# A change to a kernel

A Trainium2 kernel in raw Bass. Each change is traced through the code before it is run; then its result is given, and at the end why.

## The inputs

The reference program's inputs, by name, type and shape:

~~~text
x: float32 [4, 512, 128]
ctx_1024: float32 [4, 32, 128]
mask_BxSxS2_bf1: bool [4, 512, 32]
mask_BxS2_bf1: bool [4, 32]
mask_BxS2_ff1: float32 [4, 32]
L0_xattn_qkv_w: float32 [384, 128]
L0_xattn_qkv_b: float32 [384]
L0_xattn_sa_out_w: float32 [128, 128]
L0_xattn_sa_out_b: float32 [128]
L0_xattn_in_proj_w: float32 [384, 128]
L0_xattn_in_proj_b: float32 [384]
L0_xattn_mha_out_w: float32 [128, 128]
L0_xattn_mha_out_b: float32 [128]
L0_xattn_lin1_w: float32 [512, 128]
L0_xattn_lin1_b: float32 [512]
L0_xattn_lin2_w: float32 [128, 512]
L0_xattn_lin2_b: float32 [128]
L0_xattn_ln1_g: float32 [128]
L0_xattn_ln1_b: float32 [128]
L0_xattn_ln2_g: float32 [128]
L0_xattn_ln2_b: float32 [128]
L0_xattn_ln3_g: float32 [128]
L0_xattn_ln3_b: float32 [128]
L0_ffn_w_switch: float32 [128, 8]
L0_ffn_b_switch: float32 [8]
L0_ffn_w1: float32 [8, 128, 512]
L0_ffn_b1: float32 [8, 512]
L0_ffn_w2: float32 [8, 512, 128]
L0_ffn_b2: float32 [8, 128]
L1_xattn_Wq: float32 [128, 128]
L1_xattn_Wkv: float32 [128, 256]
L1_xattn_Wo: float32 [128, 128]
L1_ffn_slot_query: float32 [1, 16, 128]
L1_ffn_d_Wq: float32 [128, 128]
L1_ffn_d_Wk: float32 [128, 128]
L1_ffn_d_Wv: float32 [128, 128]
L1_ffn_d_Wo: float32 [128, 128]
L1_ffn_d_bq: float32 [128]
L1_ffn_d_bk: float32 [128]
L1_ffn_d_bv: float32 [128]
L1_ffn_d_bo: float32 [128]
L1_ffn_c_Wq: float32 [128, 128]
L1_ffn_c_Wk: float32 [128, 128]
L1_ffn_c_Wv: float32 [128, 128]
L1_ffn_c_Wo: float32 [128, 128]
L1_ffn_c_bq: float32 [128]
L1_ffn_c_bk: float32 [128]
L1_ffn_c_bv: float32 [128]
L1_ffn_c_bo: float32 [128]
L1_ffn_e_ln_g: float32 [16, 128]
L1_ffn_e_ln_b: float32 [16, 128]
L1_ffn_e_W1: float32 [16, 128, 512]
L1_ffn_e_b1: float32 [16, 512]
L1_ffn_e_Wg: float32 [16, 128, 512]
L1_ffn_e_bg: float32 [16, 512]
L1_ffn_e_W2: float32 [16, 512, 128]
L1_ffn_e_b2: float32 [16, 128]
L2_xattn_Wq: float32 [64, 128]
L2_xattn_Wk: float32 [64, 128]
L2_xattn_Wv: float32 [64, 128]
L2_xattn_Wout: float32 [128, 64]
L2_ffn_w_g: float32 [128, 8]
L2_ffn_c_fc: float32 [8, 128, 512]
L2_ffn_c_proj: float32 [8, 512, 128]
L3_xattn_wq: float32 [128, 128]
L3_xattn_bq: float32 [128]
L3_xattn_wk: float32 [128, 128]
L3_xattn_bk: float32 [128]
L3_xattn_wv: float32 [128, 128]
L3_xattn_bv: float32 [128]
L3_xattn_wo: float32 [128, 128]
L3_xattn_bo: float32 [128]
L3_ffn_router_w: float32 [8, 128]
L3_ffn_w1: float32 [8, 128, 256]
L3_ffn_b1: float32 [8, 256]
L3_ffn_w2: float32 [8, 256, 128]
L3_ffn_b2: float32 [8, 128]
~~~

## The kernel

This version passes the check below. Parts that the changes do not touch are left out, as marked.

~~~python
from contextlib import ExitStack
import numpy as np
import concourse.bass as bass
from concourse import mybir
ALU = mybir.AluOpType
ACT = mybir.ActivationFunctionType
AX = mybir.AxisListType
F32 = mybir.dt.float32
BF16 = mybir.dt.bfloat16
F32R = mybir.dt.float32r
U8 = mybir.dt.uint8
U32 = mybir.dt.uint32
P = 128
B = 4
S = 512
D = 128
NK = 32
C = S // P
E = 8
# ... lines 20 to 27 left out
ATT = {
# ... lines 29 to 45 left out
def attention(n):
    a = ATT[n]
    return ([("score", n, u) for u in range(a["nu"])] + [("maxima", n)]
            + [("prob", n, g) for g in range(0, a["G"], a["at_once"])] + [("mix", n), ("turn", "mix" + n, D, None, None)])
# ... lines 50 to 64 left out
SEQ2 = [("project", "CBq"), *attention("CB"), ("out", "CBo"),
        ("stats", "out", "x"), ("scale", "xn"), ("turn", "xn", D, None, None), *folded("L2"),
        ("stats", "out2", "x"), ("scale", "xs"), ("turn", "xs", D, None, None), ("router", "wr2"),
        ("choose", "m2"), ("count", "m2"), ("place", "m2")]
SEQ3 = [("sum",), ("stats", "m2", "x"), ("scale", "xn"), ("turn", "xn", D, None, "L3"), ("project", "L3q"), *attention("L3"),
# ... lines 70 to 75 stand in the diff
BUSY_RETURN = 40
EB_IN = 16 * (B + 2)
SENT = 16 * (2 * B * C + 2)
# ... lines 79 to 84 left out
MIX_TURN = {q[3:]: i for i, q in enumerate(ALL_TURNS) if q.startswith("mix")}
def tiles_of(k):
    return BY_TOKEN[ALL_TURNS[k][3:]] if ALL_TURNS[k].startswith("mix") else tuple(range(B))
# ... lines 88 to 171 left out
def build(nc, ins, out):
    ctx = ExitStack()
    with ctx:
# ... lines 175 to 179 left out
        def sem(name):
            return ctx.enter_context(nc.semaphore(name))
        x = sb("x", [P, B * C, D])
        r_ = sb("r", [P, B * C * (D + 1)])
# ... lines 184 to 188 left out
        xT = sb("xT", [P, B, S])
        qTR = under("qTR", [P, B, S])
        qT = sb("qT", [P, B, S])
        bigR = under("bigR", [P, 4, B, S])
        rank_hot = under("rank_hot", [P, B * C, P], BF16)
        big = sb("big", [P, 4, B, S])
# ... lines 195 to 207 left out
        moe_r = under("moe_r", [P, E, 1024])
        moe_w = sb("moe_w", [P, E, 1024])
        RING = 5
        SLOT_BUFS = 12
        ring_r = under("ring_r", [P, RING, 3 * 512])
# ... lines 213 to 218 left out
        kvR = under("kvR", [P, B, ATT["L3"]["R"]])
# ... lines 220 to 233 left out
        KR["L3"] = kvR
# ... lines 235 to 239 left out
        rz = sb("rz", [P, S])
        ring_flat = ring[:, :, :].rearrange("p a b -> p (a b)")
        w3 = moe_w[:, 0:E // 2, :].rearrange("p a (c n) -> p (a c) n", c=2)
        w1_high = {"m2": ring_r[:, :, :].rearrange("p a b -> p (a b)")[:, 0:E * 512].rearrange("p (e n) -> p e n", e=E),
# ... lines 244 to 249 stand in the diff
        rep = sb("rep", [P, B, P])
        vr = sb("vr", [P, B, D])
        st = sb("st", [P, B * C, 6])
# ... lines 253 to 258 left out
        kf_t = xT[:, 0, 0:2 * B * NK]
# ... lines 260 to 276 left out
        gate = sb("gate", [P, B * C, E])
# ... lines 278 to 283 left out
        rank = sb("rank", [P, B * C])
        dest_f = sb("dest_f", [P, 2, 5])
        dest = sb("dest", [P, 2 * E * 5], U32)
# ... lines 287 to 292 stand in the diff
        dm = sb("dm", [P, B, 2])
        dsum = sb("dsum", [P, B, 2])
# ... lines 295 to 301 left out
        flat = big[:, :, :, :].rearrange("p a b n -> p (a b n)")
# ... lines 303 to 310 left out
        xg_high = bigR[:, :, :, :].rearrange("p a b n -> p (a b n)")[:, 1290:2570].rearrange("p (g n) -> p g n", g=2)
# ... lines 312 to 315 left out
        ysb = qT[:, :, :].rearrange("p a b -> p (a b)")[:, 0:1280].rearrange("p (g n) -> p g n", g=2)
        row_d = nc.dram_tensor("row0", (B * S, D), F32, kind="Internal").ap()
# ... lines 318 to 323 stand in the diff
        ld_w2 = sem("ld_w2")
        ld_c = sem("ld_c")
# ... lines 326 to 342 left out
        ld_x = tile_sems("ld_x")
        back = tile_sems("back")
# ... lines 345 to 352 left out
        s_mm, s_max = tile_sems("s_mm"), tile_sems("s_max")
        m_turned, mT_ready = sem("m_turned"), sem("mT_ready")
# ... lines 355 to 361 stand in the diff
        dq_mm, qblk_ready, dv_mm, dv_sb, da_mm, att_ready = (
            sem(n) for n in ("dq_mm", "qblk_ready", "dv_mm", "dv_sb", "da_mm", "att_ready"))
        dmax, dnorm, dp_mm, dp_sb = (tile_sems(n) for n in ("dmax", "dnorm", "dp_mm", "dp_sb"))
        nm_ready, tok_act = sem("nm_ready"), sem("tok_act")
        kb_ready, kr_ready, b3_in, split = sem("kb_ready"), sem("kr_ready"), sem("b3_in"), sem("split")
        x_high, x_low, low_ready = sem("x_high"), sem("x_low"), sem("low_ready")
        x3_dve, x3_gain = sem("x3_dve"), sem("x3_gain")
# ... lines 369 to 374 stand in the diff
            lo, hi = COL_AT[name]
            return col[:, lo + i:lo + i + (n or 1)]
# ... lines 377 to 380 left out
        ident = K("ident")
        def bc(ap, shape, axes):
            for i in axes:
                ap = ap.unsqueeze(i)
            return ap.to_broadcast(shape)
        units0 = {"m0": 0, "whole": 4 * E, "m2": 4 * E + C * B}
        done0 = {"m0": 0, "whole": E, "m2": E + B}
        cols = lambda c: slice(P * c, P * c + P)
# ... lines 389 to 407 left out
        PLACED = {"m0": dict(cap=CAP0, eg=2, ranks=1, whole=0), "m2": dict(cap=CAP2, eg=1, ranks=2, whole=1)}
        for a in PLACED.values():
            a["nb"] = a["cap"] // P
            a["n"] = E - a["whole"]
            a["steps"] = a["cap"] // P
            a["groups"] = a["n"] // a["eg"]
# ... lines 414 to 419 stand in the diff
            return big[:, 2:4, t, :].rearrange("p g (c n) -> p g c n", c=C)[:, :, c, :]
        def moe_load(sp, name, w, F, done):
# ... lines 422 to 427 left out
        def diagonal(j):
            if j < 24:
                return ring_flat[:, E * 512 + B * D + P * j:E * 512 + B * D + P * (j + 1)]
            return kr_w[:, S + P * (j - 24):S + P * (j - 23)] if j < 28 else rz[:, P * (j - 28):P * (j - 27)]
        def stores(name, experts):
            before = 0 if name == "m0" else 16 * PLACED["m0"]["nb"] * E // 2
            return before + 16 * PLACED[name]["nb"] * experts
        @block.sync
        def _(sp):
            for t in range(B):
                sp.dma_start(x[:, C * t:C * t + C, :], ins["x"][t].rearrange("(c p) d -> p c d", p=P)).then_inc(ld_x[t], 16)
            sp.dma_start(row[:, 0:ROW_1], ins["row"][:, 0:ROW_1].to_broadcast([P, ROW_1])).then_inc(ld_r0, 16)
            sp.dma_start(sq[:, SQ_AT["L0q"][0]:SQ_AT["L0o"][1]], ins["sq"][:, SQ_AT["L0q"][0]:SQ_AT["L0o"][1]]).then_inc(ld_w, 16)
            sp.dma_start(row[:, ROW_1:], ins["row"][:, ROW_1:].to_broadcast([P, ROW_N - ROW_1])).then_inc(ld_r, 16)
# ... lines 442 to 453 left out
            sp.dma_start(mask2[:, :, :], ins["mask2"].to_broadcast([P, B * NK]).rearrange("p (b k) -> p b k", b=B)).then_inc(ld_s, 16)
            sp.dma_start(mask3[:, :, :], ins["mask3"].to_broadcast([P, B * NK]).rearrange("p (b k) -> p b k", b=B)).then_inc(ld_s, 16)
# ... lines 456 to 470 left out
            def rows_away():
                for t in range(B):
                    sp.wait_ge(tok_ready, 4 * ROW_TURN + t + 1)
                    sp.wait_ge(tok_act, 4 * ROW_SCALE + t + 1)
                    sp.dma_start(row_d[t * S:(t + 1) * S, :].rearrange("(c p) d -> p c d", p=P), xn[:, C * t:C * t + C, :]).then_inc(rows_eb_out, 16)
            def placed_traffic(name, k):
# ... lines 477 to 480 left out
                for g in range(a["groups"] if name == "m2" else 0):
                    if g >= 2:
                        sp.wait_ge(gT_s, g0 + g - 1)
                    rows = slice((a["whole"] + g) * a["gb"] * P, (a["whole"] + g + 1) * a["gb"] * P)
                    sp.dma_start(xg[:, g % 2, 0:a["gb"] * (D + 1)].rearrange("p (b d) -> p b d", d=D + 1),
                                 tok_d[name][rows, :].rearrange("(p b) d -> p b d", p=P)).then_inc(g_ld[g % 2], 16)
                for i in range(2):
                    sp.wait_ge(gy_st[i], stores(name, (a["n"] + 1 - i) // 2))
                for t in range(B):
                    if name == "m0":
                        sp.dma_start(yg0[:, C * t:C * t + C, :], res_d[name][t * S:(t + 1) * S, :].rearrange("(c p) d -> p c d", p=P)).then_inc(back[t], 16)
                    else:
                        sp.dma_start(yg[:, t, :, :, :].rearrange("p k c d -> p (k c) d"),
                                     res_d[name][2 * t * S:2 * (t + 1) * S, :].rearrange("(p a) d -> p a d", p=P)).then_inc(back[t], 16)
# ... lines 495 to 500 left out
            sp.wait_ge(att_ready, B)
# ... lines 502 to 505 left out
                slot_load(q)
            sp.wait_ge(ey_use, EY_ALL)
# ... lines 508 to 515 stand in the diff
        def _(pe):
            mm = nc.tensor.matmul
            n = dict(turn=0, proj=0, smax=0, att=0, blk=0, g=0, h=0, normed=0, after_average=0, mix=0)
# ... lines 519 to 522 left out
            def turn(src, width, affine, fold):
                k = n["turn"]
                n["turn"] += 1
                mixes = src.startswith("mix")
# ... lines 527 to 544 left out
            def project(name):
# ... lines 546 to 548 left out
                width = w.shape[1]
                def stage(t):
                    pe.wait_ge(xT_ready, turns(k, t))
                    mm(ps[2 * t + 1][0:width, :], w, xT[:, t, :], start=True, stop=True).then_inc(proj_mm, 1)
                return stage
            def out_tokens(name):
                w = wout[name]
                width = w.shape[0]
# ... lines 557 to 568 left out
            def up(f):
                k, blk = n["turn"] - 1, n["blk"]
                n["blk"] += 1
                def stage(t):
# ... lines 573 to 577 left out
                    mm(ps[2 * t + 1 - f % 2][:, :], W("L0l1")[:, cols(f)], xT[:, t, :], start=True, stop=True).then_inc(blk_mm[t], 1)
# ... lines 579 to 618 left out
            def prob(name, g0):
# ... lines 620 to 623 left out
                rows = PD // a["G"]
# ... lines 625 to 638 left out
            def mix(name):
# ... lines 640 to 646 left out
                def stage(t):
                    pe.wait_ge(kv_ready, KV[name] + 1)
                    pe.wait_ge(blk_sb[t], blk)
                    if t in BY_TOKEN[name]:
                        for c in range(C):
# ... lines 652 to 654 left out
                            if c % 2:
                                last.then_inc((z_mm, av_mm)[c // 2], 1)
# ... lines 657 to 660 left out
                    last.then_inc(z_mm, 1)
# ... lines 662 to 759 left out
            def fuse():
                def stage(t):
                    if t == 0:
# ... lines 763 to 765 left out
                        mm(ps[7][:, D:2 * D], V("L0bv").to_broadcast([P, P]), W("L0so"), start=True, stop=True).then_inc(fuse_mm, 1)
# ... lines 767 to 774 left out
            def sum_fetched():
                def stage(t):
                    pe.wait_ge(back[t], 16 * 2)
# ... lines 778 to 782 left out
            make = dict(sum=sum_fetched, turn=turn, project=project, fuse=fuse, keys=keys, out=out_tokens, up=up, down=down, score=score, maxima=maxima, prob=prob,
                        mix=mix, fscore=fscore, fsoft=fsoft, fout=fout, router=router, values=values, dscore=dscore, dturn=dturn,
# ... lines 785 to 799 left out
            def fold_weights():
# ... lines 801 to 804 left out
                low, high = slice(0, 64), slice(64, P)
# ... lines 806 to 832 left out
            def whole_expert(loaded):
                pe.wait_ge(loaded, 32 * E)
                pe.wait_ge(split, 8)
                def hidden(t):
                    pe.wait_ge(low_ready, t + 1)
                    for f in range(4):
                        if t >= 1:
                            pe.wait_ge(h_act, n["h"] - 3)
# ... lines 841 to 844 left out
                def results(t, units):
                    pe.wait_ge(h_act, units)
# ... lines 847 to 858 left out
            def placed(name, k, loaded, bias, prepares):
# ... lines 860 to 875 left out
                g0, h0 = n["g"], n["h"]
                pe.wait_ge(loaded, 32 * E)
                if name == "m2":
                    pe.wait_ge(split, 8)
# ... lines 880 to 887 left out
                        last = nc.tensor.transpose(ps[b // 4][:, cols(b % 4)], xg[:, g % 2, b * (D + 1):b * (D + 1) + D] if name == "m2" else xg0[:, g * gb + b, :], ident)
                    last.then_inc(gT_m, 1)
                    n["g"] += 1
                def hidden(i, between=None):
# ... lines 892 to 896 left out
                    for f in range(4):
# ... lines 898 to 901 left out
                        for j in range(a["pieces"]):
                            u = n["h"] - h0
                            if u >= 4:
                                pe.wait_ge(h_act, n["h"] - 3)
                            tokens = slice(at + j * N, at + (j + 1) * N)
                            if name == "m2":
                                high, low = w1_high[name][:, e, cols(f)], w1_low[name][:, e, cols(f)]
# ... lines 909 to 918 left out
                def results(i, units, blocks=range(nb)):
                    e = i + a["whole"]
                    pe.wait_ge(h_act, units)
                    for b in blocks:
# ... lines 923 to 929 left out
                        if bias is not None:
                            last = mm(o, ident[0:E, e:e + 1].to_broadcast([E, P]), bias[:, :], start=False, stop=True)
# ... lines 932 to 936 left out
                early = a["n"] - 2 if name == "m2" else a["n"]
# ... lines 938 to 946 left out
            def mix_product(e, t, f, bank):
                product(bank, w1_high["m3"][:, e, cols(f)], w1_low["m3"][:, e, cols(f)], qTR[:, t, :], xnR[:, t, :])
                n["h"] += 1
            mix_units = []
            def first():
                def stage(t):
# ... lines 953 to 959 stand in the diff
                return stage
            make["first"] = first
            def mixture(w, F, loaded, bias):
                FC = F // P
                units = list(mix_units)
                def hidden(i):
                    e, t = divmod(i, B)
                    for f in range(FC):
# ... lines 968 to 984 stand in the diff
                    pe.wait_ge(y_used, 3)
                    nc.tensor.transpose(ps[6][:, 0:P], gate[:, :, :].rearrange("p a b -> p (a b)"), ident).then_inc(gT_mm, 1)
                def bias_rows(tiles):
                    pe.wait_ge(gT_sb, 1)
                    for t in tiles:
                        if t != 1:
                            pe.wait_ge(y_used, (4, 0, 5, 6)[t])
                        mine = slice(C * E * t, C * E * (t + 1))
                        mm(ps[7 - t % 2][:, :], gateT[mine, :], bias[mine, :, :].rearrange("p c d -> p (c d)"),
                           start=True, stop=True).then_inc(gb_mm, 1)
                pe.wait_ge(loaded, 32 * E)
# ... lines 996 to 1002 stand in the diff
                        bias_rows((2, 3))
                    outputs(i)
                    if i == B - 1:
# ... lines 1006 to 1011 stand in the diff
                pe.wait_ge(slot_rows, 1)
                nc.tensor.transpose(ps[1][:, 0:P], hrow, ident).then_inc(slot_mm, 1)
# ... lines 1014 to 1020 left out
                for i in range(2 * SE):
                    k, gated, j = i // 8, i // 4 % 2, i % 4
                    e = 4 * k + j
                    last = mm(ps[3 + gated][quad(j), :], hTm[:, quad(e)], unit(i), start=k == 0, stop=k == QK - 1)
                    if i == 2 * SE - 1:
                        last.then_inc(slot_mm, 1)
                    elif i % 3 == 2:
                        last.then_inc(ey_use, 1)
                pe.wait_ge(slot_rows, 3)
                for f in range(4):
                    last = nc.tensor.transpose(ps[6][:, cols(f)], uu[:, cols(f)], ident)
# ... lines 1032 to 1041 left out
                nc.tensor.transpose(ps[7][:, 0:P], orow[:, :], ident).then_inc(slot_mm, 1)
# ... lines 1043 to 1046 left out
            pe.wait_ge(back[0], 16)
# ... lines 1048 to 1056 left out
        def _(act):
            A = nc.scalar.activation
            n = dict(turn=0, proj=0, blk=0, h=0, moe=0, norm=0, scale=0, smax=0, soft=0)
            def turn(src, width, affine, fold):
                k = n["turn"]
                n["turn"] += 1
                def stage(t):
# ... lines 1064 to 1066 left out
                    if affine:
                        A(xT[:, t, :], ps[2 * t][:, :], ACT.Identity, bias=V("b" + affine), scale=V("g" + affine)).then_inc(xT_ready, 1)
                    elif src == "soft":
                        A(big[:, 0, t, 256:256 + P * width], ps[2 * t][:, 0:P * width], ACT.Identity).then_inc(xT_ready, 1)
                    else:
                        A(xT[:, t, :], ps[2 * t][:, :], ACT.Identity).then_inc(xT_ready, 1)
                        if k == LAST_TURN:
                            A(qTR[:, t, :], ps[2 * t][:, :], ACT.Identity).then_inc(x_high, 1)
                return stage
            def project(name):
# ... lines 1077 to 1079 left out
                def stage(t):
                    act.wait_ge(proj_mm, 4 * k + t + 1)
                    A(qT[:, t, :], ps[2 * t + 1][:, :], ACT.Identity, bias=V(bias) if bias else 0.0).then_inc(proj_ready, 1)
# ... lines 1083 to 1086 left out
            def prob(name, g0):
# ... lines 1088 to 1091 left out
                def stage(t):
# ... lines 1093 to 1095 left out
                    for g in range(g0, g0 + m):
                        act.wait_ge(blk_mm[t], blk + g - g0 + 1)
                        A(big[0:RB, g, t, :], ps[2 * t + 1 - g % 2][0:RB, :], ACT.Exp, bias=bias, scale=a["scale"]).then_inc(blk_sb[t], 1)
                return stage
            def fsoft(name):
                smax, f = n["smax"], n["soft"]
                n["soft"] += 1
                def stage(t):
                    act.wait_ge(s_max[t], smax)
                    A(soft(name, t), soft(name, t), ACT.Exp, scale=ATT[name]["scale"]).then_inc(f_exp, 1)
# ... lines 1106 to 1108 left out
            def up(f):
                blk = n["blk"]
                n["blk"] += 1
                def stage(t):
                    act.wait_ge(blk_mm[t], blk + 1)
                    A(big[:, f, t, :], ps[2 * t + 1 - f % 2][:, :], ACT.Relu, bias=V("L0bl1", f)).then_inc(blk_sb[t], 1)
# ... lines 1115 to 1123 left out
            def dturn(g):
                def stage(t):
                    act.wait_ge(dp_mm[t], g + 1)
                    A(big[:, 2 + g, t, :], ps[2 * t + 1 - g][:, :], ACT.Identity).then_inc(dp_sb[t], 1)
# ... lines 1128 to 1142 left out
            def round_keys(name):
                a = ATT[name]
                act.wait_ge(kb_ready, KV[name] + 1)
                A(KR[name][0:a["PD"], :, :], KB[name][0:a["PD"], :, :], ACT.Identity).then_inc(kr_ready, 1)
# ... lines 1147 to 1153 left out
            def chances():
                act.wait_ge(gate_e, n["moe"] + 1)
                A(ga[:, :, :], ga[:, :, :], ACT.Exp).then_inc(gate_ep, 1)
                n["moe"] += 1
            def whole_high():
                for t in range(B):
                    act.wait_ge(xT_ready, turns(WHOLE_TURN, t))
                    A(qTR[:, t, :], xT[:, t, :], ACT.Identity).then_inc(x_high, 1)
            def whole_expert(fn):
                for t in range(B):
                    if t >= 2:
                        act.wait_ge(gy_mm, done0["whole"] + t - 1)
                    for f in range(4):
                        act.wait_ge(h_mm, n["h"] + 1)
                        A(hid[:, t % 2, f, 0:S], ps[2 + f][:, :], fn).then_inc(h_act, 1)
                        n["h"] += 1
            def placed(name, k, fn, bias):
                a = PLACED[name]
                for i in range(a["n"]):
                    e = i + a["whole"]
                    if name == "m2" and i == 2:
                        round_keys("L3")
                    if i >= 2 or name == "m2":
                        act.wait_ge(gy_mm, done0[name] + (a["steps"] * (i - 1) if i else -1))
                    for f in range(4):
                        for j in range(a["pieces"]):
                            u = n["h"] - units0[name]
                            act.wait_ge(h_mm, n["h"] + 1)
                            A(hid[:, i % 2, f, j * a["N"]:(j + 1) * a["N"]], ps[2 + u % 4][:, 0:a["N"]], fn,
                              bias=V(bias, e * 4 + f) if bias else 0.0).then_inc(h_act, 1)
                            n["h"] += 1
            def mix_unit(e, t, f):
                act.wait_ge(h_mm, n["h"] + 1)
                bank = ps[2 * t + f] if e == 0 else ps[(2 * (e * B + t) + f) % 6]
                A(big[:, 2 * (e % 2) + f, t, :], bank[:, :], ACT.Gelu, bias=V("m3b1", 2 * e + f)).then_inc(h_act, 1)
                n["h"] += 1
            def first():
                def stage(t):
                    for f in range(2):
                        mix_unit(0, t, f)
# ... lines 1194 to 1199 stand in the diff
                        A(gateT, ps[6][:, 0:P], ACT.Identity).then_inc(gT_sb, 1)
                    if i >= AHEAD:
# ... lines 1202 to 1207 stand in the diff
            act.wait_ge(minus_half, 1)
            A(early[:, :], half[:, 0:1], ACT.Identity)
            act.wait_ge(ld_c, 32)
# ... lines 1211 to 1214 left out
            A(eu, uu, ACT.Silu).then_inc(e_silu, 1)
            act.wait_ge(e_h, 2)
            A(eg, gg, ACT.Silu).then_inc(e_silu, 1)
# ... lines 1218 to 1222 left out
            placed("m2", 1, ACT.Gelu, None)
            wavefront(make, SEQ3)
            chances()
            mixture()
        @block.vector
        def _(dve):
            v = nc.vector
            n = dict(chain=0, out=0, smax=0, att=0, lg=0, norm=0, fold=0, two=0, mix=0, soft=0)
            nb = B * C
            def link(i):
                n["chain"] += 1
                i.then_inc(dve_chain, 1)
                dve.wait_ge(dve_chain, n["chain"])
            def chunks(t):
                return slice(C * t, C * t + C)
            def stats(added, dst):
# ... lines 1239 to 1243 left out
                def stage(t):
# ... lines 1245 to 1247 left out
                    if added == "out":
                        dve.wait_ge(out_mm, 4 * out_k + t + 1)
                        bank = ps[2 * t + 1]
# ... lines 1251 to 1269 left out
                    else:
                        dve.wait_ge(ld_x[t], 16)
# ... lines 1272 to 1316 left out
            def fscore(name):
                n["smax"] += 1
                smax, H = n["smax"], ATT[name]["H"]
                def stage(t):
# ... lines 1321 to 1326 left out
                    v.tensor_tensor(soft(name, t), soft(name, t), bc(top, [P, C, H, NK], [3]), ALU.subtract).then_inc(s_max[t], 1)
                return stage
            def fsoft(name):
                f, H = n["soft"], ATT[name]["H"]
                n["soft"] += 1
                def stage(t):
                    dve.wait_ge(f_exp, 4 * f + t + 1)
                    total = rs[:, chunks(t), 0:H]
                    link(v.tensor_reduce(total, soft(name, t), AX.X, ALU.add))
                    link(v.reciprocal(total, total))
                    v.tensor_tensor(soft(name, t), soft(name, t), bc(total, [P, C, H, NK], [3]), ALU.mult).then_inc(tok_ready, 1)
                return stage
            def mix(name):
# ... lines 1340 to 1344 left out
                def by_token(t):
                    if name == "L0":
                        dve.wait_ge(res_ready, 4 * (fold - 1) + t + 1)
                    for j in range(2):
                        dve.wait_ge((z_mm, av_mm)[j], 4 * k + t + 1)
# ... lines 1350 to 1357 left out
                def stage(t):
# ... lines 1359 to 1361 left out
                    dve.wait_ge(z_mm, 4 * k + t + 1)
# ... lines 1363 to 1366 left out
                    v.tensor_tensor(xT[:, t, :], ps[2 * t][:, :], rz[:, :], ALU.mult).then_inc(tok_ready, 1)
                return stage
            def router(name):
                k = n["lg"]
                n["lg"] += 1
                def stage(t):
# ... lines 1373 to 1376 left out
                    elif name == "wr3":
                        v.tensor_copy(lg[:, chunks(t), :], s_).then_inc(lg_read, 1)
# ... lines 1379 to 1381 left out
            def values():
                def stage(t):
                    dve.wait_ge(dv_mm, t + 1)
                    v.tensor_copy(r[:, chunks(t), :], ps[2 * t][:, :].rearrange("p (c d) -> p c d", c=C)).then_inc(dv_sb, 1)
# ... lines 1386 to 1394 left out
            def dturn(g):
                def stage(t):
                    dve.wait_ge(blk_sb[t], dblk0 + g + 1)
                    link(v.reciprocal(drs[:, t, g:g + 1], dsum[:, t, g:g + 1]))
                    v.tensor_scalar(big[:, g, t, :], big[:, g, t, :], drs[:, t, g:g + 1], None, ALU.mult).then_inc(dnorm[t], 1)
                return stage
            def daverage():
                def stage(t):
# ... lines 1403 to 1409 left out
                    v.tensor_scalar(a_, a_, V("Dbv"), None, ALU.add).then_inc(att_ready, 1)
# ... lines 1411 to 1454 left out
            def prepared(name):
# ... lines 1456 to 1468 left out
                RB, PD = a["RB"], a["PD"]
# ... lines 1470 to 1476 left out
            def fuse():
                def stage(t):
                    if t == 0:
                        dve.wait_ge(fuse_mm, 1)
                        v.tensor_tensor(W("L0v"), ps[7][:, 0:D], ident, ALU.add).then_inc(fused, 1)
# ... lines 1482 to 1537 left out
            def second_largest():
                v.scalar_tensor_tensor(out=lg2[:, :, :], in0=oh[:, 0:nb, :], scalar=-BIG, in1=lg[:, :, :],
                                       op0=ALU.mult, op1=ALU.add)
                v.tensor_tensor(ga[:, :, :], lg[:, :, :], bc(gm[:, :], [P, nb, E], [2]), ALU.subtract).then_inc(gate_e, 1)
                n["two"] += 1
            def whole_low_of(t):
                dve.wait_ge(x_high, t + 1)
                if t >= 2:
                    dve.wait_ge(h_mm, units0["whole"] + C * (t - 1))
                v.tensor_tensor(whole_low[:, t % 2, :], xT[:, t, :], qTR[:, t, :].bitcast(F32), ALU.subtract).then_inc(low_ready, 1)
            def whole_out(t):
                dve.wait_ge(gy_mm, done0["whole"] + t + 1)
                v.tensor_copy(whole_y[:, chunks(t), :], ps[6 + t % 2][:, :].rearrange("p (c d) -> p c d", c=C)).then_inc(gy_sb, 1)
            def evacuate(name, k):
# ... lines 1552 to 1554 left out
                def group(g):
                    dve.wait_ge(gT_m, g0 + g + 1)
                    if g >= 2:
                        dve.wait_ge(h_mm, units0[name] + 4 * a["pieces"] * eg * (g - 1))
# ... lines 1559 to 1575 left out
                for i_ in range(a["n"]):
# ... lines 1577 to 1579 left out
                    if name == "m2":
# ... lines 1581 to 1583 left out
                        for j in range(2 * nb * i_ // a["n"], 2 * nb * (i_ + 1) // a["n"]):
                            i = v.tensor_scalar(diagonal(j), ident, wgt[:, j:j + 1], None, ALU.mult)
# ... lines 1586 to 1597 left out
            def fetched(name, t):
                dve.wait_ge(back[t], 16)
# ... lines 1600 to 1603 left out
            def add_bias_rows():
                for t in range(B):
                    dve.wait_ge(gb_mm, t + 1)
# ... lines 1607 to 1624 stand in the diff
            slot_queries()
            v.tensor_scalar(drop[:, :], rank[:, :], float(CAP0), None, ALU.is_gt)
            v.tensor_scalar(wgt[:, 0:nb], rank[:, :], float(CAP0), None, ALU.is_le)
# ... lines 1628 to 1639 left out
            link(v.tensor_scalar(hrow, orow[:, :], mv[:, 0, 0:1], rstd[:, 0:1], ALU.subtract, ALU.mult))
# ... lines 1641 to 1643 left out
            dve.wait_ge(slot_zero, 1)
# ... lines 1645 to 1649 left out
            dve.wait_ge(e_silu, 2)
            v.tensor_tensor(uu, eu, eg, ALU.mult).then_inc(slot_rows, 1)
            dve.wait_ge(slot_mm, 4)
            dve.wait_ge(slot_zero, 2)
# ... lines 1654 to 1690 left out
            evacuate("m2", 1)
            v.tensor_tensor(b2_blocks, bc(b2m3[:, :], [P, C, D], [1]), bc(K("chunk"), [P, C, D], [2]), ALU.mult)
            wavefront(make, SEQ3, "mix")
# ... lines 1694 to 1705 left out
            link(v.tensor_tensor(lg2[:, :, :], lg2[:, :, :], ga[:, :, :], ALU.mult))
            link(v.tensor_reduce(gs[:, :], lg2[:, :, :], AX.X, ALU.add))
            link(v.tensor_scalar(gs[:, :], gs[:, :], 1e-9, None, ALU.add))
# ... lines 1709 to 1718 stand in the diff
            heads_in = keys_in.rearrange("p (b k) -> p b k", b=B)
            n = dict(norm=0, chain=0, turn=0, scale=0)
            residual = []
            def link(i):
                n["chain"] += 1
                i.then_inc(pool_chain, 1)
                pool.wait_ge(pool_chain, n["chain"])
            def rstd_of(rows, t, width, done):
                tt = slice(C * t, C * t + width)
                link(g_.tensor_scalar(rstd[0:rows, tt], mv[0:rows, tt, 1], EPS, None, ALU.add))
                g_.tensor_tensor(rstd[0:rows, tt], rstd[0:rows, tt], half[0:rows, 0:width], ALU.pow).then_inc(done, 1)
            def stats(added, dst):
                n["norm"] += 1
                k = n["norm"]
                def stage(t):
# ... lines 1734 to 1736 left out
                    g_.tensor_scalar(rstd[:, tt], mv[:, tt, 1], EPS, None, ALU.add).then_inc(pool_chain, 1)
                    g_.tensor_scalar(negmean[:, tt], mv[:, tt, 0], -1.0, None, ALU.mult)
                    pool.wait_ge(pool_chain, n["chain"])
                    g_.tensor_tensor(rstd[:, tt], rstd[:, tt], half[:, :], ALU.pow).then_inc(rstd_ready[t], 1)
                    pool.wait_ge(rstd_ready[t], k)
                    g_.tensor_tensor(negmean[:, tt], negmean[:, tt], rstd[:, tt], ALU.mult).then_inc(nm_ready, 1)
# ... lines 1743 to 1767 left out
            def gain():
                k = n["scale"] - 1
                def stage(t):
# ... lines 1771 to 1773 left out
                    g_.tensor_tensor(xn[:, tt, :], xn[:, tt, :], bc(ROW("g3"), [P, C, D], [1]), ALU.mult).then_inc(x3_gain, 1)
                return stage
            def up(f):
# ... lines 1777 to 1780 left out
                def stage(t):
                    tt = slice(C * t, C * t + C)
                    g_.tensor_tensor(x[:, tt, :], x[:, tt, :], bc(ROW("b3"), [P, C, D], [1]), ALU.add).then_inc(b3_in, 1)
                return stage
            def maxima(name):
                if name not in ("CB", "L3"):
                    return None
                mix, w, width, loaded = ("m2", moe_w, 512, ld_m2) if name == "CB" else ("m3", w3, 256, ld_m3)
                def stage(t):
                    if t == 0:
                        pool.wait_ge(loaded, 32 * E)
                    for e in (2 * t, 2 * t + 1):
# ... lines 1793 to 1798 stand in the diff
                    return None
                def stage(t):
                    pool.wait_ge(x_high, B + t + 1)
                    g_.tensor_tensor(xnR[:, t, :], xT[:, t, :], qTR[:, t, :].bitcast(F32), ALU.subtract).then_inc(x_low, 1)
                return stage
            def choose(name):
                def stage(t):
                    pool.wait_ge(oh_ready, t + 1)
                    tt = slice(C * t, C * t + C)
                    g_.tensor_tensor(named[:, tt, :, :], bc(oh[:, tt, :], [P, C, 2, E], [2]),
# ... lines 1809 to 1811 left out
            def gather():
                pool.wait_ge(rows_ready, 1)
                pool.wait_ge(rows_eb_out, 16 * B)
                for e in range(E):
                    g_.indirect_dma_start(out=xg0[:, e, :], out_offset=None, in_=row_d,
                                          in_offset=bass.IndirectOffsetOnAxis(ap=rows_at[:, e:e + 1], axis=0), bounds_check=B * S - 1,
# ... lines 1818 to 1852 left out
            def values_by_heads(name):
# ... lines 1854 to 1868 left out
                g_.tensor_copy(VZ[name][:, :, :, a["hb"] * dh:], bc(sel, [P, nz, G, a["hb"]], [1, 1])).then_inc(kv_ready, 1)
# ... lines 1870 to 1892 left out
            g_.memset(zero[:, D:D + 1], SKIP).then_inc(zeroed, 1)
            g_.memset(attT[:, :], 0.0).then_inc(zeroed, 1)
            g_.memset(half[:, :], -0.5).then_inc(minus_half, 1)
# ... lines 1896 to 1903 left out
            g_.memset(hTm[:, :], 0.0).then_inc(slot_zero, 1)
# ... lines 1905 to 1907 left out
            g_.memset(uTm[:, :, :], 0.0).then_inc(slot_zero, 1)
# ... lines 1909 to 1914 left out
            for j in range(B * C, 2 * B * C):
                send("m2", j)
            pool.wait_ge(sent, SENT)
# ... lines 1918 to 1923 stand in the diff
    i = {k: np.asarray(v) for k, v in inputs.items()}
    T = lambda a: a.T
# ... lines 1926 to 1951 left out
    rows = {
# ... lines 1953 to 1959 left out
    m3 = i["mask_BxS2_ff1"]
# ... lines 1961 to 1985 left out
~~~

## The check

Each version is built for the chip and then run in the instruction-level simulator with its race detector on. The run must end, and the outputs must be finite and agree with the reference within bounds. A version can fail by a data race, a semaphore race, a deadlock, NaN or inf, wrong values, a read of memory that it has not written, or a refusal by the build. The simulator fills memory that was never written with NaN and refuses most reads of bytes that still belong to an earlier tile.

## Change 1, to the kernel above

~~~diff
--- before.py
+++ after.py
@@ -70,6 +70,8 @@
         ("out", "L3o"), ("stats", "out", "x"), ("scale", "xn"), ("turn", "xn", D, None, None), ("router", "wr3"), ("gap",), ("first",)]
 AHEAD = 2 * B
 LEAD = 6
+BY_ROWS = (0, 7)
+FLIPPED = [i for i in range(B, 7 * B)]
 NORM_X3 = 4
 ACT_SHARE = 2
 BUSY = 14
@@ -244,6 +246,10 @@
                    "m3": moe_r[:, E // 2:E // 2 + E // 4, :].rearrange("p a (c n) -> p (a c) n", c=4)}
         w1_low = {"m2": moe_r[:, :, 0:512],
                   "m3": moe_r[:, 0:E // 2, :].rearrange("p a (c n) -> p (a c) n", c=2)[:, :, 0:256]}
+        w2_high = moe_r[:, E // 2 + E // 4:, :].rearrange("p a (c n) -> p (a c) n", c=4)
+        w2_low = moe_r[:, 0:E // 2, :].rearrange("p a (c n) -> p (a c) n", c=2)[:, :, 256:512]
+        act_high = [kvR, ring_r[:, :, :].rearrange("p a b -> p (a b)")[:, E * 512:E * 512 + B * S].rearrange("p (b s) -> p b s", b=B)]
+        gate_rows = ring_flat[:, 0:2 * B * S].rearrange("p (b k s) -> p b k s", b=B, k=2)
         VB["L3"] = ring_flat[:, E * 512:E * 512 + B * D].rearrange("p (b w) -> p b w", b=B)
         KB["L3"] = r.rearrange("p (b c) d -> p b (c d)", b=B)
         kts = sb("kts", [P, B * NK])
@@ -287,6 +293,8 @@
         zero = sb("zero", [P, D + 1])
         drop = sb("drop", [P, B * C])
         gateT = r_[:, 0:P]
+        gated = r_[:, S:3 * S].rearrange("p (k s) -> p k s", k=2)
+        total = xT
         b2_blocks = rep[:, :, :]
         qblk = sb("qblk", [P, SE, SLOTS])
         dqT = sb("dqT", [P, SLOTS])
@@ -318,6 +326,7 @@
         tok_d = {"m2": nc.dram_tensor("tok2", (E * CAP2, D + 1), F32, kind="Internal").ap()}
         res_d = {"m0": nc.dram_tensor("res0", (B * S, D), F32, kind="Internal").ap(),
                  "m2": nc.dram_tensor("res2", (2 * B * S, D), F32, kind="Internal").ap()}
+        gate_d = nc.dram_tensor("gate_d", (B * E * C, P), F32, kind="Internal").ap()
         ps = [ctx.enter_context(nc.psum_tensor(f"ps{i}", [P, 512], F32)) for i in range(8)]
         ld_vo = sem("ld_vo")
         ld_w = sem("ld_w")
@@ -355,7 +364,7 @@
         blk_mm, blk_sb = tile_sems("blk_mm"), tile_sems("blk_sb")
         av_mm = sem("av_mm")
         f_mm, f_sb, f_exp = sem("f_mm"), sem("f_sb"), sem("f_exp")
-        z_mm = sem("z_mm")
+        z_mm, gates_away = sem("z_mm"), sem("gates_away")
         h_mm, h_act, y_mm, y_used = sem("h_mm"), sem("h_act"), sem("y_mm"), sem("y_used")
         lg_mm, oh_ready, cum_mm = sem("lg_mm"), sem("oh_ready"), sem("cum_mm")
         gate_e, gate_ep, gate_ready, gT_mm, gT_sb, gb_mm = (sem(n) for n in ("gate_e", "gate_ep", "gate_ready", "gT_mm", "gT_sb", "gb_mm"))
@@ -369,6 +378,11 @@
         o_var, o_rstd = sem("o_var"), sem("o_rstd")
         slot_mm, slot_rows, slot_zero, e_h, e_silu, ey_use = (
             sem(n) for n in ("slot_mm", "slot_rows", "slot_zero", "e_h", "e_silu", "ey_use"))
+        high_act, HIGH_ACT = e_silu, 2
+        high_dve, HIGH_DVE = low_ready, B
+        rest_ready, REST = slot_zero, 2
+        total_ready, TOTAL = att_ready, B
+        gate_in, GATE_IN = (ld_x, back), (16, 16 * 2)
         def W(name):
             return sq[:, slice(*SQ_AT[name])]
         def V(name, i=0, n=None):
@@ -414,6 +428,7 @@
             a["gb"] = a["nb"] * a["eg"]
             a["pieces"] = 1 if a["cap"] <= 512 else 2
             a["N"] = a["cap"] // a["pieces"]
+        mix_h0 = units0["m2"] + 4 * PLACED["m2"]["pieces"] * PLACED["m2"]["n"]
         def soft(name, t):
             return big[:, 0, t, 0:C * ATT[name]["R"]].rearrange("p (c h k) -> p c h k", c=C, h=ATT[name]["H"])
         def probs_T(t, c):
@@ -508,8 +523,17 @@
             moe_load(sp, "m2", moe_w, 512, ld_m2)
             placed_traffic("m2", 1)
             moe_load(sp, "m3", w3, 256, ld_m3)
+            sp.wait_ge(gT_sb, 1)
+            sp.dma_start(gate_d, gateT).then_inc(gates_away, 16)
+            sp.wait_ge(gates_away, 16)
+            rows = gate_d.rearrange("(t c e) p -> t e c p", t=B, c=C)
+            for i in FLIPPED:
+                e, t = divmod(i, B)
+                if e >= 3:
+                    sp.wait_ge(y_used, i - B + 1)
+                sp.dma_start(gate_rows[:, t, e % 2, :].rearrange("p (c n) -> p c n", c=C), rows[t, e].unsqueeze(0).to_broadcast([P, C, P])).then_inc(gate_in[e % 2][t], 16)
             for t in range(B):
-                sp.wait_ge(y_used, E * B + t + 1)
+                sp.wait_ge(y_used, E * B + 2 * t + 2)
                 sp.dma_start(out[t].rearrange("(c p) d -> p c d", p=P), x[:, C * t:C * t + C, :]).then_inc(rows_eb_out, 16)
             sp.wait_ge(rows_eb_out, EB_IN + 16 * B)
         @block.tensor
@@ -953,7 +977,7 @@
                     pe.wait_ge(x_low, t + 1)
                     pe.wait_ge(lg_read, t + 1)
                     if t == 0:
-                        pe.wait_ge(split, 16)
+                        pe.wait_ge(split, 16 + E - len(BY_ROWS))
                     for f in range(2):
                         mix_product(0, t, f, ps[2 * t + f][:, :])
                     mix_units.append(n["h"])
@@ -968,17 +992,38 @@
                         pe.wait_ge(h_act, n["h"] - 5)
                         mix_product(e, t, f, ps[(i * FC + f) % 6][:, :])
                     return n["h"]
-                def outputs(i):
+                def bank_free(q):
+                    if q >= B:
+                        pe.wait_ge(y_used, B + q - 1)
+                    elif q >= 2:
+                        pe.wait_ge(y_used, q - 1)
+                    return ps[7 - q % 2 if q >= B else 6 + q % 2]
+                def outputs_by_rows(i, q):
                     pe.wait_ge(h_act, units[i])
-                    if i >= B:
-                        pe.wait_ge(y_used, B + i - 1)
-                    elif i >= 2:
-                        pe.wait_ge(y_used, i - 1)
+                    bank = bank_free(q)
                     e = i // B
                     for c in range(C):
                         for f in range(FC):
-                            last = mm(ps[7 - i % 2 if i >= B else 6 + i % 2][:, cols(c)], big[:, FC * (e % 2) + f, i % B, cols(c)],
+                            last = mm(bank[:, cols(c)], big[:, FC * (e % 2) + f, i % B, cols(c)],
                                       w[:, e, F + P * f:F + P * f + P], start=f == 0, stop=f == FC - 1)
+                    last.then_inc(y_mm, 1)
+                def outputs(i):
+                    e, t = divmod(i, B)
+                    if e in BY_ROWS:
+                        return outputs_by_rows(i, i)
+                    pe.wait_ge(rest_ready, REST + FC * (i - B + 1))
+                    bank = bank_free(i)
+                    for f in range(FC):
+                        rest = bigR[:, FC * (e % 2) + f, t, :]
+                        mm(bank[:, :], w2_high[:, e, cols(f)], act_high[f][:, t, :], start=f == 0, stop=False)
+                        mm(bank[:, :], w2_high[:, e, cols(f)], rest, start=False, stop=False)
+                        last = mm(bank[:, :], w2_low[:, e, cols(f)], act_high[f][:, t, :], start=False, stop=f == FC - 1)
+                    last.then_inc(y_mm, 1)
+                def totals_turned(t, q):
+                    pe.wait_ge(total_ready, TOTAL + len(FLIPPED) - 2 * B + t + 1)
+                    bank = bank_free(q)
+                    for c in range(C):
+                        last = nc.tensor.transpose(bank[:, cols(c)], total[:, t, cols(c)], ident)
                     last.then_inc(y_mm, 1)
                 def gates_turned():
                     pe.wait_ge(gate_ready, 1)
@@ -996,7 +1041,7 @@
                 for i in range(B, LEAD):
                     units.append(hidden(i))
                 pe.wait_ge(h_act, units[B - 1])
-                for i in range(E * B):
+                for i in range((E - 1) * B):
                     if i == B:
                         bias_rows((0, 1))
                         units.append(hidden(i + LEAD))
@@ -1006,6 +1051,9 @@
                         gates_turned()
                     if i != B and i + LEAD < E * B:
                         units.append(hidden(i + LEAD))
+                for t in range(B):
+                    outputs_by_rows((E - 1) * B + t, (E - 1) * B + 2 * t)
+                    totals_turned(t, (E - 1) * B + 2 * t + 1)
             def slot_experts():
                 pe.wait_ge(att_ready, B)
                 mm(ps[0][:, 0:D], attT[:, :], W("Do"), start=True, stop=True).then_inc(slot_mm, 1)
@@ -1194,6 +1242,13 @@
                 return stage
             make["first"] = first
             def mixture():
+                h0 = n["h"] - 2 * B
+                def high(i):
+                    t = i % B
+                    act.wait_ge(h_act, h0 + 2 * i + 1)
+                    if i >= 2 * B:
+                        act.wait_ge(y_mm, i - B + 1)
+                    A(act_high[0][:, t, :], big[:, 2 * (i // B % 2), t, :], ACT.Identity).then_inc(high_act, 1)
                 for i in range(B, E * B):
                     if i == LEAD + B - 1:
                         act.wait_ge(gT_mm, 1)
@@ -1202,6 +1257,8 @@
                         act.wait_ge(y_mm, i - AHEAD + 1)
                     for f in range(2):
                         mix_unit(i // B, i % B, f)
+                    if i - 1 in FLIPPED:
+                        high(i - 1)
             act.dma_start(con[:, :], ins["con"]).then_inc(ld_c, 16)
             act.dma_start(sq[:, 0:SQ_AT["L0so"][1]], ins["sq"][:, 0:SQ_AT["L0so"][1]]).then_inc(ld_vo, 16)
             act.dma_start(col[:, :], ins["col"]).then_inc(ld_c, 16)
@@ -1607,18 +1664,59 @@
                     dve.wait_ge(y_used, t + 1)
                     v.tensor_tensor(x[:, chunks(t), :], x[:, chunks(t), :],
                                     ps[7 - t % 2][:, :].rearrange("p (c d) -> p c d", c=C), ALU.add).then_inc(y_used, 1)
-            def experts(e):
+            def weighted(i, q):
+                e, t = divmod(i, B)
+                dve.wait_ge(y_mm, q + 1)
+                if e:
+                    dve.wait_ge(y_used, B + q)
+                bank = ps[7 - q % 2 if e else 6 + q % 2]
+                for c in range(C):
+                    last = v.scalar_tensor_tensor(out=x[:, C * t + c, :], in0=bank[:, cols(c)],
+                                                  scalar=gate[:, C * t + c, e:e + 1], in1=x[:, C * t + c, :],
+                                                  op0=ALU.mult, op1=ALU.add)
+                last.then_inc(y_used, 1)
+            def high(i):
+                if i not in FLIPPED:
+                    return
+                e, t = divmod(i, B)
+                dve.wait_ge(h_act, mix_h0 + 2 * i + 2)
+                if i >= 2 * B:
+                    dve.wait_ge(y_mm, i - B + 1)
+                v.tensor_copy(act_high[1][:, t, :], big[:, 2 * (e % 2) + 1, t, :]).then_inc(high_dve, 1)
+            def gated_add(i):
+                e, t = divmod(i, B)
+                dve.wait_ge(y_used, B + i + 1)
+                if e == 2:
+                    dve.wait_ge(y_used, B + i - B + 1)
+                else:
+                    dve.wait_ge(total_ready, TOTAL + i - 3 * B + 1)
+                v.tensor_tensor(total[:, t, :], total[:, t, :], gated[:, i % 2, :], ALU.add).then_inc(total_ready, 1)
+            def gated_product(i):
+                e, t = divmod(i, B)
+                dve.wait_ge(y_mm, i + 1)
+                dve.wait_ge(gate_in[e % 2][t], GATE_IN[e % 2] + 16 * ((e + 1) // 2))
+                if i >= 2 * B + 2:
+                    dve.wait_ge(total_ready, TOTAL + i - 2 - 2 * B + 1)
+                o = total[:, t, :] if e == 1 else gated[:, i % 2, :]
+                v.tensor_tensor(o, ps[7 - i % 2][:, :], gate_rows[:, t, e % 2, :], ALU.mult).then_inc(y_used, 1)
+                if i > 2 * B:
+                    gated_add(i - 1)
+            def mixture():
+                for i in range(B):
+                    weighted(i, i)
+                    high(i + B)
+                add_bias_rows()
+                for i in FLIPPED:
+                    gated_product(i)
+                    high(i + B)
+                gated_add(FLIPPED[-1])
                 for t in range(B):
-                    i = e * B + t
-                    dve.wait_ge(y_mm, i + 1)
-                    if e:
-                        dve.wait_ge(y_used, i + 1)
-                    bank = ps[7 - i % 2 if e else 6 + i % 2]
-                    for c in range(C):
-                        last = v.scalar_tensor_tensor(out=x[:, C * t + c, :], in0=bank[:, cols(c)],
-                                                      scalar=gate[:, C * t + c, e:e + 1], in1=x[:, C * t + c, :],
-                                                      op0=ALU.mult, op1=ALU.add)
-                    last.then_inc(y_used, 1)
+                    q = (E - 1) * B + 2 * t
+                    weighted((E - 1) * B + t, q)
+                    dve.wait_ge(y_mm, q + 2)
+                    dve.wait_ge(y_used, B + q + 1)
+                    v.tensor_tensor(x[:, chunks(t), :], x[:, chunks(t), :],
+                                    ps[7 - (q + 1) % 2][:, :].rearrange("p (c d) -> p c d", c=C), ALU.add).then_inc(y_used, 1)
             wavefront(make, SEQ0, "mix")
             rows_of()
             fold_keys()
@@ -1709,10 +1807,7 @@
             link(v.reciprocal(gs[:, :], gs[:, :]))
             v.tensor_tensor(gate[:, :, :], lg2[:, :, :], bc(gs[:, :], [P, nb, E], [2]), ALU.mult).then_inc(gate_ready, 1)
             dve.wait_ge(gate_ready, 1)
-            experts(0)
-            add_bias_rows()
-            for e in range(1, E):
-                experts(e)
+            mixture()
         @block.gpsimd
         def _(pool):
             g_ = nc.gpsimd
@@ -1793,6 +1888,9 @@
                         link(g_.tensor_copy(w1_high[mix][:, e, :], w[:, e, 0:width]))
                         g_.tensor_tensor(w1_low[mix][:, e, :], w[:, e, 0:width], w1_high[mix][:, e, :].bitcast(F32),
                                          ALU.subtract).then_inc(split, 1)
+                        if mix == "m3" and e not in BY_ROWS:
+                            link(g_.tensor_copy(w2_high[:, e, :], w[:, e, width:2 * width]))
+                            g_.tensor_tensor(w2_low[:, e, :], w[:, e, width:2 * width], w2_high[:, e, :].bitcast(F32), ALU.subtract).then_inc(split, 1)
                 return stage
             def router(name):
                 if name != "wr3":
@@ -1918,6 +2016,12 @@
             by_heads("L3")
             deliver("m2", 1)
             wavefront(make, SEQ3)
+            for i in FLIPPED:
+                e, t = divmod(i, B)
+                for f in range(2):
+                    pool.wait_ge((high_act, high_dve)[f], (HIGH_ACT, HIGH_DVE)[f] + i - B + 1)
+                    act = big[:, 2 * (e % 2) + f, t, :]
+                    g_.tensor_tensor(bigR[:, 2 * (e % 2) + f, t, :], act, act_high[f][:, t, :].bitcast(F32), ALU.subtract).then_inc(rest_ready, 1)
 def kernel(**inputs):
     import concourse.bacc as _bacc
     from concourse.bass_utils import run_bass_kernel_spmd as _run
~~~

### Trace

1. The hunks, in order.
- Constants: `BY_ROWS = (0, 7)`, `FLIPPED` = 4..27.
- Views: `w2_high` (moe_r rows 6..7), `w2_low` (moe_r rows 0..3, columns 256:512), `act_high` (kvR and ring_r 4096:6144), `gate_rows` (ring 0:4096), `gated` (r_ 512:1536), `total = xT`.
- A DRAM tensor `gate_d` and a semaphore `gates_away`.
- Reused semaphores: e_silu, low_ready, slot_zero, att_ready, ld_x, back, each with a base. `mix_h0` is added.
- SP: the gates go to DRAM and return as broadcast rows; the output waits change.
- PE: the split wait becomes 22; flipped outputs; totals transposed; the tail is rebuilt.
- ACT: `high` for f=0. DVE: `mixture` replaces `experts`. Pool: the second weight halves are split, and a rest loop is added.

2. Views and shapes. `w3` is [P,8,512] over moe_w rows 0..3. `w2_high` has 2*1024/256 = 8 experts in rows 6..7, beside `w1_high["m3"]` in rows 4..5. `w2_low` covers columns 256:512, exactly the bytes of `w[:, e, width:2*width]` if moe_r lies under moe_w, as the existing in-place `w1_low` implies. r_ holds 2064 elements, so 1536 fits. `KR[name][0:PD] <- KB[name][0:PD]`, with KB["L3"] [.., 4, 512], gives kvR a width of 512. ring_r has 7680 columns, so 6144 fits. The new views add no SBUF.

3. Who still needs moe rows 6..7? They held m2 experts 6 and 7. Pool runs the L3 `maxima` after `deliver("m2", 1)` in its program, so the m2 results have been produced. The copy is linked before the subtraction that overwrites its source. Experts 0 and 7 stay plain in moe_w for `w[:, e, F+...]`. Split count: m2 8, m3 8 + 6 = 22, and the wait is 16+8-2 = 22. That agrees.

4. Semaphore bases. e_silu has two visible increments (uu and gg) and base 2. low_ready gets one per tile in `whole_low_of`, base 4. slot_zero shows two memsets and DVE waits for 2, base 2. att_ready is waited at B, base 4. back[t] is waited at 32, ld_x[t] at 16. Earlier waits on these are all passed before mixture work begins. For e=1: back 32+16; e=3: 32+32; e=5: 32+48. For e=2, 4, 6: ld_x 32, 48, 64. `(e+1)//2` gives 1,2,3 and 1,2,3.

5. Could two DMAs on one gate semaphore be in flight together? For i=12 (e=3,t=0) SP waits y_used >= 9. Products 4.. raise y_used to B+i+1, so product 4 gives 9; it read slot (0,1) and had waited on that slot's DMA. For i=27 the wait is 24, which is product 19. Each slot's DMA has landed and been read before the next is issued. `gates_away` 16 separates the DRAM write from the reads, which the Trainium skill's DMA page requires of dependent DMAs.

6. Gate layout. The transpose of `gate` "p a b" gives row a*8+e with a = 4t+c, which is "(t c e) p". `rows[t, e]` is [c, p], broadcast over 128 partitions to "p (c n)". Tokens in the flipped bank run as c*128+n. It matches. The ring 0:4096 users visible are the m2 high weights, read by PE long before gT_mm and hence gT_sb.

7. y_used and banks 6/7. Tile products 0..3 give 4, bias adds give 8, product i gives 5+i, so product 27 gives 32. PE q=4 takes ps7: wait 7 is the add of bias tile 2, ps7's last user. q=5: wait 8, ps6. q=6: wait 9, product 4. q=28: wait 31, product 26. Tail: weighted q=28 gives 33, total add gives 34; q=30 waits 33 on ps7. The last add gives 40, and SP's waits are 34, 36, 38, 40. The x add waits B+q+1 = 33, ordering it behind `weighted`. y_mm is one per q, waited at q+1 and q+2.

8. In-place rest. Pool overwrites big with act minus high. f=0 waits on ACT's copy, f=1 on DVE's; each copy waited h_act for that unit. DVE's `mix_h0 + 2i + 2` and ACT's `h0 + 2i + 1` share a base, since n["h"] there is mix_h0+8. PE waits rest_ready 2+2(i-3): 4 for i=4, 50 for i=27, Pool's totals. ACT rewrites a big slot for i only after y_mm i-7, output i-8.

9. act_high reuse. For i=8, both writers wait y_mm >= 5, output 4, which read act_high and had waited on Pool. At i=27: y_mm >= 24, output 23. First writes i=4..7: kvR was read by L3 scores and ring 4096:6144 by diagonals and L3 values. PE issued those before the mixture matmuls, and the PE page says MATMULs complete in program order; Pool's value reads precede kv_ready. This is ordered.

10. Does ACT's `high` close a cycle? ACT runs mix 9, then high(8), needing output 4. PE's context shows output 4 behind hidden(10) and the bias rows. hidden(10) f=1 needs h_act of 16 units, through tile 7, done; gateT is copied before mix 9. Output 4 needs rest 4, from high(4) after mix 5 and DVE's high(4) after weighted(0). Later, hidden(i+6) needs mix i+3, preceded by high(i+1), needing output i-3, already issued. DVE's high(i+4) needs mix i+4, preceded by high(i+2), needing output i-2, issued before. At i=28 ACT does high(27); 28..31 are not flipped. No cycle.

11. Totals. e=1 products write xT. Its readers are Pool's x_low subtraction, which PE waited on in `first`, and the router matmuls. hidden reads qTR and xnR, not xT. Add i (8..27) makes total_ready 4+i-7. Product 10 waits 5, add 8, before reusing gated[0]. Add 8 waits y_used 9, product 4; add 12 waits total_ready 5, add 8. Product 9 calls add 8 and the tail calls add 27, so all 20 occur. PE waits 4+16+t+1, tile t's e=6 add.

12. Arithmetic and legality. w2[K,D] stationary and activation[K,512] moving give [D, tokens] in one bank, start only at the first of six matmuls, stop at the last. The omitted low-by-rest term is tiny. Experts 1..6 go through total, 0 and 7 through x, the bias through bias rows. Pool touches only SBUF; each DVE product has one PSUM input. `gated` in `slot_experts` and `total` in `fsoft` are function locals, so the closures see the build's views.

13. Weighing. No count, bank or lifetime fails in the printed lines. The riskiest access is Pool's in-place overwrite of big, closed by the high_act/high_dve waits before it and PE's rest_ready wait after it. The residual doubt is unseen users of the ring, kvR and r_. The forecast is a pass.

Verdict before the run: it passes the check (chance of passing: 86 in 100).

### Result

The version passed the check. It also gave the right result on a Trainium2 chip.

## Why change 1 passed

A near version failed with a semaphore race:

~~~text
SemaphoreRace: DVE (I-5831) waits for semaphore $147 back0 >= 48, which can be met by SP (I-220) (incremented it to 48) and also by SP (I-224) (incremented it to 64): on hardware the wait may pass after either.
~~~

From that version to this one:

~~~diff
--- before.py
+++ after.py
@@ -383,5 +383,5 @@
         rest_ready, REST = slot_zero, 2
         total_ready, TOTAL = att_ready, B
-        gate_in, GATE_IN = back, 16 * 2
+        gate_in, GATE_IN = (ld_x, back), (16, 16 * 2)
         def W(name):
             return sq[:, slice(*SQ_AT[name])]
@@ -532,5 +532,5 @@
                 if e >= 3:
                     sp.wait_ge(y_used, i - B + 1)
-                sp.dma_start(gate_rows[:, t, e % 2, :].rearrange("p (c n) -> p c n", c=C), rows[t, e].unsqueeze(0).to_broadcast([P, C, P])).then_inc(gate_in[t], 16)
+                sp.dma_start(gate_rows[:, t, e % 2, :].rearrange("p (c n) -> p c n", c=C), rows[t, e].unsqueeze(0).to_broadcast([P, C, P])).then_inc(gate_in[e % 2][t], 16)
             for t in range(B):
                 sp.wait_ge(y_used, E * B + 2 * t + 2)
@@ -1695,5 +1695,5 @@
                 e, t = divmod(i, B)
                 dve.wait_ge(y_mm, i + 1)
-                dve.wait_ge(gate_in[t], GATE_IN + 16 * e)
+                dve.wait_ge(gate_in[e % 2][t], GATE_IN[e % 2] + 16 * ((e + 1) // 2))
                 if i >= 2 * B + 2:
                     dve.wait_ge(total_ready, TOTAL + i - 2 - 2 * B + 1)
~~~

The fragile place is the return of the gate rows. SP issues the loads for e=1 (i=4..7) and e=2 (i=8..11) with nothing between them, because `if e >= 3` skips the wait. For one tile, two loads are therefore in flight at once. They write different slots through `e % 2`, so the memory is safe and only the count is at risk.

In the near version both raised `back[t]`. The message names back0 >= 48, met by SP I-220 (48) or I-224 (64). These are likely the loads of i=4 and i=8, four SP ids apart. The DMA page gives the chip's reason: up to 16 engines each add one, so another transfer's early increments can fill the count before the first has landed. The product could then read stale rows.

Here `gate_in[e % 2][t]` sends even e to `ld_x[t]` and odd e to `back[t]`. The same semaphore is next raised by e+2. Before that, SP waits `y_used, i - B + 1`: for i=12 that is 9, reached by product 4, which had itself waited `back[0]` >= 48. So each semaphore has one load in flight. The targets follow: 48, 64, 80 on `back`, and 32, 48, 64 on `ld_x`. The rule is in the message and the DMA page.

The trace in hindsight. The forecast was right. Step 5 decided it: it asked whether two loads on one gate semaphore can be in flight, and closed it with the wait of 9 for i=12 and 24 for i=27. Step 4 had the targets right. Neither said that e=1 and e=2 of one tile do overlap, and step 13 ranked Pool's overwrite of `big` as riskiest instead. Steps 3, 4, 6 and 9 rested partly on left-out lines: what `deliver` waits for, earlier users of the reused semaphores, and other users of the ring and `kvR`. The pass settles those doubts for the simulator, and the chip run gave the right values.

To carry over. When a change streams loads through two slots, check that every increment a wait does not count is ordered after that wait or after the increments it counted, not just that the slots are separate: where a wait counts only the first of two increments of the same semaphore, find what orders the second, first trips included.
